# Ordering of the last batch's softmax normalisation on the vector engine in the attention stage, where the closing jobs are spread over several PSUM banks

A Trainium2 kernel in raw Bass, reviewed for correctness before it was run.

## The reference

~~~python
import numpy as np
import jax
import jax.numpy as jnp
def _softmax(x, axis=-1):
    return jax.nn.softmax(x, axis=axis)
def _gelu(x):
    return jax.nn.gelu(x, approximate=True)
def _silu(x):
    return jax.nn.silu(x)
def _sigmoid(x):
    return jax.nn.sigmoid(x)
def _layernorm(x, axis=-1, eps=1e-05):
    m = jnp.mean(x, axis=axis, keepdims=True)
    v = jnp.var(x, axis=axis, keepdims=True)
    return (x - m) / jnp.sqrt(v + eps)
def _scatter_add(tgt, idx, src, axis=0):
    return tgt.at[idx].add(src)
def _segment_sum(src, seg, n):
    return jax.ops.segment_sum(src, seg, n)
kernel_name = 'mk_macaron_d2_jaxref_r8_5c6e75'
def setup_inputs(seed: int=0):
    np.random.seed(seed)
    _w = jnp.asarray
    def _L0_attn_setup():
        import jax, jax.numpy as jnp
        import numpy as np
        key = jax.random.key(seed)
        ks = jax.random.split(key, 6)
        Bsz, S, H, N = (4, 512, 128, 32)
        return {'x': jax.random.normal(ks[0], (Bsz, S, H), jnp.float32), 'A': jax.random.normal(ks[1], (N, N), jnp.float32) * 0.01, 'Bm': jax.random.normal(ks[2], (N, N), jnp.float32) * 0.01, 'C': jax.random.normal(ks[3], (H, N), jnp.float32) * 0.01, 'D': jnp.full((H,), 0.01, jnp.float32), 'W_in': jax.random.normal(ks[4], (N, H), jnp.float32) / np.sqrt(H).astype(np.float32), 'b_in': jnp.zeros((N,), jnp.float32)}
    _L0_attn_in = _L0_attn_setup()
    def _L0_ffn_setup():
        import jax, jax.numpy as jnp
        import numpy as np
        B, S, H, E, DFF = (4, 512, 128, 8, 512)
        key = jax.random.key(seed)
        k0, k1, k2, k3 = jax.random.split(key, 4)
        hidden_states = jax.random.normal(k0, (B, S, H), dtype=jnp.float32)
        gate_w = jax.random.normal(k1, (E, H), dtype=jnp.float32) * 0.02
        w1 = jax.random.normal(k2, (E, H, DFF), dtype=jnp.float32) * 0.02
        b1 = jnp.zeros((E, DFF), dtype=jnp.float32)
        w2 = jax.random.normal(k3, (E, DFF, H), dtype=jnp.float32) * 0.02
        b2 = jnp.zeros((E, H), dtype=jnp.float32)
        return {'hidden_states': hidden_states, 'gate_w': gate_w, 'w1': w1, 'b1': b1, 'w2': w2, 'b2': b2}
    _L0_ffn_in = _L0_ffn_setup()
    def _L1_attn_setup():
        import jax, jax.numpy as jnp
        import numpy as np
        N_HEADS = 16
        ROPE_BASE = 10000.0
        def _rope_tables(seq_len, d_head, dtype):
            inv_freq = 1.0 / ROPE_BASE ** (jnp.arange(0, d_head, 2, dtype=jnp.float32) / d_head)
            t = jnp.arange(seq_len, dtype=jnp.float32)
            freqs = t[:, None] * inv_freq[None, :]
            return (jnp.cos(freqs).astype(dtype), jnp.sin(freqs).astype(dtype))
        def _apply_rope(x, cos, sin):
            half = x.shape[-1] // 2
            x1, x2 = (x[..., :half], x[..., half:])
            return jnp.concatenate([x1 * cos - x2 * sin, x2 * cos + x1 * sin], axis=-1)
        key = jax.random.key(seed)
        k1, k2, k3 = jax.random.split(key, 3)
        d_model = 128
        x = jax.random.normal(k1, (2, 256, d_model), dtype=jnp.float32)
        w_qkv = jax.random.normal(k2, (d_model, 3 * d_model), dtype=jnp.float32) * d_model ** (-0.5)
        w_out = jax.random.normal(k3, (d_model, d_model), dtype=jnp.float32) * d_model ** (-0.5)
        return {'x': x, 'w_qkv': w_qkv, 'w_out': w_out}
    _L1_attn_in = _L1_attn_setup()
    def _L1_ffn_setup():
        import jax, jax.numpy as jnp
        import numpy as np
        LN_EPS = 1e-05
        NORM_EPS = 1e-12
        def _layernorm(x, gamma, beta):
            mu = x.mean(axis=-1, keepdims=True)
            var = ((x - mu) ** 2).mean(axis=-1, keepdims=True)
            return (x - mu) * jax.lax.rsqrt(var + LN_EPS) * gamma + beta
        def _l2norm(x, axis):
            n = jnp.sqrt((x ** 2).sum(axis=axis, keepdims=True))
            return x / jnp.maximum(n, NORM_EPS)
        key = jax.random.key(seed)
        ks = jax.random.split(key, 4)
        B, N, D, E, S, H = (64, 32, 128, 16, 16, 32)
        x = jax.random.normal(ks[0], (B, N, D), dtype=jnp.float32)
        mu = jax.random.normal(ks[1], (D, E, S), dtype=jnp.float32) / np.sqrt(D)
        w1 = jax.random.normal(ks[2], (E, D, H), dtype=jnp.float32) * np.sqrt(2.0 / D)
        w2 = jax.random.normal(ks[3], (E, H, D), dtype=jnp.float32) * np.sqrt(2.0 / (H + D))
        return {'x': x, 'ln_gamma': jnp.ones((D,), jnp.float32), 'ln_beta': jnp.zeros((D,), jnp.float32), 'mu': mu, 'scale': jnp.ones((1,), jnp.float32), 'w1': w1, 'b1': jnp.zeros((E, H), jnp.float32), 'w2': w2, 'b2': jnp.zeros((E, D), jnp.float32)}
    _L1_ffn_in = _L1_ffn_setup()
    _d = {'L0_attn_x': _L0_attn_in['x'], 'L0_attn_A': _L0_attn_in['A'], 'L0_attn_Bm': _L0_attn_in['Bm'], 'L0_attn_C': _L0_attn_in['C'], 'L0_attn_D': _L0_attn_in['D'], 'L0_attn_W_in': _L0_attn_in['W_in'], 'L0_attn_b_in': _L0_attn_in['b_in'], 'L0_ffn_gate_w': _L0_ffn_in['gate_w'], 'L0_ffn_w1': _L0_ffn_in['w1'], 'L0_ffn_b1': _L0_ffn_in['b1'], 'L0_ffn_w2': _L0_ffn_in['w2'], 'L0_ffn_b2': _L0_ffn_in['b2'], 'L1_attn_w_qkv': _L1_attn_in['w_qkv'], 'L1_attn_w_out': _L1_attn_in['w_out'], 'L1_ffn_ln_gamma': _L1_ffn_in['ln_gamma'], 'L1_ffn_ln_beta': _L1_ffn_in['ln_beta'], 'L1_ffn_mu': _L1_ffn_in['mu'], 'L1_ffn_scale': _L1_ffn_in['scale'], 'L1_ffn_w1': _L1_ffn_in['w1'], 'L1_ffn_b1': _L1_ffn_in['b1'], 'L1_ffn_w2': _L1_ffn_in['w2'], 'L1_ffn_b2': _L1_ffn_in['b2']}
    _x0 = _d['L0_attn_x']
    _d['L0_attn_x'] = jax.random.normal(jax.random.fold_in(jax.random.key(seed), 1), (8, 512, 128), dtype=_x0.dtype)
    del _x0
    return _d
def reference(L0_attn_x, L0_attn_A, L0_attn_Bm, L0_attn_C, L0_attn_D, L0_attn_W_in, L0_attn_b_in, L0_ffn_gate_w, L0_ffn_w1, L0_ffn_b1, L0_ffn_w2, L0_ffn_b2, L1_attn_w_qkv, L1_attn_w_out, L1_ffn_ln_gamma, L1_ffn_ln_beta, L1_ffn_mu, L1_ffn_scale, L1_ffn_w1, L1_ffn_b1, L1_ffn_w2, L1_ffn_b2):
    def _L0_attn_ref(x, A, Bm, C, D, W_in, b_in):
        import jax, jax.numpy as jnp
        import numpy as np
        u = jnp.einsum('bsh,nh->bsn', x, W_in) + b_in
        uB = jnp.einsum('bsn,mn->bsm', u, Bm)
        def step(h, uB_t):
            h = h @ A + uB_t
            return (h, h)
        h0 = jnp.zeros((x.shape[0], A.shape[0]), x.dtype)
        _, hs = jax.lax.scan(step, h0, jnp.swapaxes(uB, 0, 1))
        hs = jnp.swapaxes(hs, 0, 1)
        return jnp.einsum('bsn,hn->bsh', hs, C) + D
    def _L0_ffn_ref(hidden_states, gate_w, w1, b1, w2, b2):
        import jax, jax.numpy as jnp
        import numpy as np
        B, S, H, E, DFF = (4, 512, 128, 8, 512)
        b, s, h = hidden_states.shape
        x = hidden_states.reshape(-1, h)
        gate_logits = x @ gate_w.T
        gate_probs = jax.nn.softmax(gate_logits, axis=-1)
        expert_idx = jnp.argmax(gate_probs, axis=-1)
        expert_w = jnp.take_along_axis(gate_probs, expert_idx[:, None], axis=1)[:, 0]
        out = jnp.zeros_like(x)
        n_experts = w1.shape[0]
        for e in range(n_experts):
            ye = jax.nn.relu(x @ w1[e] + b1[e]) @ w2[e] + b2[e]
            sel = (expert_idx == e)[:, None]
            out = out + jnp.where(sel, ye * expert_w[:, None], 0.0)
        return out.reshape(b, s, h)
    def _L1_attn_ref(x, w_qkv, w_out):
        import jax, jax.numpy as jnp
        import numpy as np
        N_HEADS = 16
        ROPE_BASE = 10000.0
        def _rope_tables(seq_len, d_head, dtype):
            inv_freq = 1.0 / ROPE_BASE ** (jnp.arange(0, d_head, 2, dtype=jnp.float32) / d_head)
            t = jnp.arange(seq_len, dtype=jnp.float32)
            freqs = t[:, None] * inv_freq[None, :]
            return (jnp.cos(freqs).astype(dtype), jnp.sin(freqs).astype(dtype))
        def _apply_rope(x, cos, sin):
            half = x.shape[-1] // 2
            x1, x2 = (x[..., :half], x[..., half:])
            return jnp.concatenate([x1 * cos - x2 * sin, x2 * cos + x1 * sin], axis=-1)
        B, S, D = x.shape
        H = N_HEADS
        dh = D // H
        scale = dh ** (-0.5)
        qkv = x @ w_qkv
        q, k, v = jnp.split(qkv, 3, axis=-1)
        def to_heads(t):
            return t.reshape(B, S, H, dh).transpose(0, 2, 1, 3)
        q, k, v = (to_heads(q), to_heads(k), to_heads(v))
        cos, sin = _rope_tables(S, dh, x.dtype)
        q = _apply_rope(q, cos, sin)
        k = _apply_rope(k, cos, sin)
        scores = jnp.einsum('bhqd,bhkd->bhqk', q, k) * scale
        causal = jnp.tril(jnp.ones((S, S), dtype=bool))
        scores = jnp.where(causal, scores, jnp.finfo(scores.dtype).min)
        attn = jax.nn.softmax(scores, axis=-1)
        out = jnp.einsum('bhqk,bhkd->bhqd', attn, v)
        out = out.transpose(0, 2, 1, 3).reshape(B, S, D)
        return out @ w_out
    def _L1_ffn_ref(x, ln_gamma, ln_beta, mu, scale, w1, b1, w2, b2):
        import jax, jax.numpy as jnp
        import numpy as np
        LN_EPS = 1e-05
        NORM_EPS = 1e-12
        def _layernorm(x, gamma, beta):
            mu = x.mean(axis=-1, keepdims=True)
            var = ((x - mu) ** 2).mean(axis=-1, keepdims=True)
            return (x - mu) * jax.lax.rsqrt(var + LN_EPS) * gamma + beta
        def _l2norm(x, axis):
            n = jnp.sqrt((x ** 2).sum(axis=axis, keepdims=True))
            return x / jnp.maximum(n, NORM_EPS)
        B, N, D = x.shape
        _, E, S = mu.shape
        xn = _layernorm(x, ln_gamma, ln_beta)
        x_unit = _l2norm(xn, axis=-1)
        mu_unit = _l2norm(mu, axis=0)
        logits = jnp.einsum('bnd,des->bnes', x_unit * scale, mu_unit)
        dispatch = jax.nn.softmax(logits, axis=1)
        combine = jax.nn.softmax(logits.reshape(B, N, E * S), axis=-1).reshape(B, N, E, S)
        slot_in = jnp.einsum('bnd,bnes->besd', xn, dispatch)
        h = jax.nn.gelu(jnp.einsum('besd,edh->besh', slot_in, w1) + b1[None, :, None, :], approximate=False)
        slot_out = jnp.einsum('besh,ehd->besd', h, w2) + b2[None, :, None, :]
        out = jnp.einsum('besd,bnes->bnd', slot_out, combine)
        return out
    x = L0_attn_x
    x = x + 0.5 * _L0_ffn_ref(_layernorm(x, axis=-1), L0_ffn_gate_w, L0_ffn_w1, L0_ffn_b1, L0_ffn_w2, L0_ffn_b2)
    x = x + _L0_attn_ref(_layernorm(x, axis=-1), L0_attn_A, L0_attn_Bm, L0_attn_C, L0_attn_D, L0_attn_W_in, L0_attn_b_in)
    x = x + 0.5 * _L0_ffn_ref(_layernorm(x, axis=-1), L0_ffn_gate_w, L0_ffn_w1, L0_ffn_b1, L0_ffn_w2, L0_ffn_b2)
    x = x + 0.5 * _L1_ffn_ref(_layernorm(x, axis=-1), L1_ffn_ln_gamma, L1_ffn_ln_beta, L1_ffn_mu, L1_ffn_scale, L1_ffn_w1, L1_ffn_b1, L1_ffn_w2, L1_ffn_b2)
    x = x + _L1_attn_ref(_layernorm(x, axis=-1), L1_attn_w_qkv, L1_attn_w_out)
    x = x + 0.5 * _L1_ffn_ref(_layernorm(x, axis=-1), L1_ffn_ln_gamma, L1_ffn_ln_beta, L1_ffn_mu, L1_ffn_scale, L1_ffn_w1, L1_ffn_b1, L1_ffn_w2, L1_ffn_b2)
    return x
_drawn_inputs = setup_inputs
def setup_inputs(seed=0):
    import zlib
    import numpy as np
    out = dict(_drawn_inputs(seed))
    spreads = {'L0_attn_D': (0.009999999776482582, 0.6),
     'L0_attn_b_in': (0.0, 0.8),
     'L0_ffn_b1': (0.0, 0.8),
     'L0_ffn_b2': (0.0, 0.426),
     'L1_ffn_ln_gamma': (1.0, 0.6),
     'L1_ffn_ln_beta': (0.0, 0.661),
     'L1_ffn_b1': (0.0, 0.8),
     'L1_ffn_b2': (0.0, 0.946)}
    factors = {'L0_attn_A': 8.0,
     'L0_attn_Bm': 8.0,
     'L0_attn_C': 8.0,
     'L0_attn_W_in': 8.0,
     'L0_ffn_w1': 5.046,
     'L0_ffn_w2': 3.909,
     'L1_ffn_mu': 28.151,
     'L1_ffn_w1': 4.048,
     'L1_ffn_w2': 3.497}
    for name, (base, spread) in spreads.items():
        noise = np.random.default_rng([zlib.crc32(name.encode()), seed]).standard_normal(out[name].shape)
        drawn = base * np.exp(spread * noise) if base else spread * noise
        out[name] = jnp.asarray(drawn.astype(out[name].dtype))
    for name, factor in factors.items():
        out[name] = (out[name] * factor).astype(out[name].dtype)
    return out
~~~

## The kernel before

This version failed with a data race:

~~~text
RaceCondition: Single-core race (core 0)
WRITE(o_den) without proper synchronization with prior op READ(o_den) which is DVE instruction #2382, but this WRITE is only synchronized with DVE instructions through #2381.
Prior Instruction I-6628 : DVE TensorTensor wait:S[a4_steps]>=29 out=[dt.float32@arena2_set+9216:[[10752, 128], [8, 8], [64, 2], [1, 8]]] in=[dt.float32@psum_set+3584:[[4096, 128], [32, 16], [1, 8]], dt.float32@o_den_set:[[16, 128], [1, 16], [0, 8]]] op=AluOpType.mult  update:S[a4_misc_read]++1
Current Instruction I-6630 : DVE Reciprocal wait:S[a4_misc_mm]>=108 out=[dt.float32@o_den_set:[[16, 128], [1, 16]]] in=[dt.float32@psum_set+8:[[4096, 128], [32, 16]]]  update:S[a4_steps]++1
~~~

Parts that the change does not touch are left out, as marked.

~~~python
from contextlib import ExitStack
import concourse.bass as bass
import numpy as np
from concourse import mybir
F32 = mybir.dt.float32
BF16 = mybir.dt.bfloat16
I32 = mybir.dt.int32
ALU = mybir.AluOpType
ACT = mybir.ActivationFunctionType
AX = mybir.AxisListType
P = 128
B, S, D = 8, 512, 128
T = B * S // P
TB = S // P
N = 32
NJ = P // N
LEVELS = 9
E, F = 8, 512
FC = F // P
ROWS = T + E - 1
ME, MS, MH = 16, 16, 32
SLOTS = ME * MS
MG = P // MH
H, DH = 16, 8
Q_PART, K_PART = (0, 0, 1, 0, 2, 1), (0, 1, 0, 2, 0, 1)
STACK = DH * len(Q_PART)
E_AT = (0, 512, 1024, 896)
E_LEN = 1280
BIG = 1e30
MINUS_ONES = float(np.array([0xBF80BF80], np.uint32).view(np.float32)[0])
STACKS = 4
AHEAD = 6
NOWHERE = 8192
EPS = 1e-5
C_ID, C_EM, C_TILE, C_TCOL, C_P1, C_TRI, C_IOTA, C_ONE = 0, 128, 384, 423, 455, 456, 584, 712
C_ALL = C_ONE + 256
R_COS, R_SIN, R_MQ, R_ALL = 0, S, 2 * S, 3 * S
# ... lines 38 to 78 left out
def build(nc, a, consts, rotary, out, xhat_dram, yrow_dram, stages="fsf"):
    ctx = ExitStack()
    with ctx:
        def sb(name, shape, dt=F32):
            return ctx.enter_context(nc.sbuf_tensor(name, shape, dt))
        def sem(name):
            return ctx.enter_context(nc.semaphore(name))
        psum = ctx.enter_context(nc.psum_tensor("psum", [P, 8 * 512], F32))
# ... lines 87 to 114 left out
        BN = E * D // P
# ... lines 116 to 330 left out
        MIXW = 16 * (5 + 2 * MG + ME)
# ... lines 332 to 347 left out
        GT = 8
        GROUPS = T // GT
# ... lines 350 to 398 left out
        SHARED = GROUPS // 2
        BY_SCALAR, BY_VECTOR = T - TB * (GROUPS - SHARED), TB * (GROUPS - SHARED)
# ... lines 401 to 419 left out
        def normalise_scalar(act, n, s, at, stored=None, stored_at=None):
            def tiles(g):
                act.wait_ge(ready_sem, GROUPS * n + g + 1)
                for r in range(GT if g < SHARED else TB):
                    if r % TB == 0 and g:
                        act.wait_ge(s["turned"], at["turned"] + GT * g - TB + r)
                        if stored is not None:
# ... lines 427 to 438 left out
        FFN_COUNTS = dict(v=0, normed=BY_SCALAR, normed_v=BY_VECTOR, turned=T, xT_ready=B, gated=B, log_ready=1, exp_ready=1,
                          one_ready=1, ranked=1, hot_ready=T, tile_ready=1, inverted=1, rows_ready=1, expert_ready=1, g_turned=ROWS,
                          xgT=ROWS, h_mm=ROWS, h_out=ROWS, h_turned=ROWS, hT_ready=ROWS, y_mm=ROWS, y_ready=ROWS)
        RING_COUNTS = dict(stored=[16 * 4] * 2, gathered=[16 * len(range(i, ROWS, AHEAD)) for i in range(AHEAD)],
# ... lines 443 to 446 left out
        def ffn(n):
# ... lines 448 to 563 left out
            def scalar(act):
                normalise_scalar(act, n, s, at, stored, at["stored"])
                act.wait_ge(s["one_ready"], at["one_ready"] + 1)
                nc.scalar.activation(r_log[:], r_exp[:], ACT.Exp).then_inc(s["exp_ready"], 1)
                if n == 0 and "s" in stages:
                    scan_setup_scalar(act)
                if n == early:
# ... lines 571 to 586 left out
            def tensor(pe):
# ... lines 588 to 604 left out
                pe.matmul(bank[3][:, 256:512], ones_bf[:], one_hot, start=True, stop=True).then_inc(s["ranked"], 1)
                if n == 0 and "s" in stages:
                    scan_setup_tensor(pe)
                    powers_tensor(pe, range(1, LEVELS - 2))
# ... lines 609 to 614 left out
                last.then_inc(s["inverted"], 1)
                if n == 0 and "s" in stages:
                    powers_tensor(pe, range(LEVELS - 2, LEVELS))
                pe.wait_ge(s["rows_ready"], at["rows_ready"] + 1)
# ... lines 619 to 755 left out
        BY_ACT = 6
        MIX_COUNTS = dict(v=0, centered=GROUPS * BY_ACT, centered_v=GROUPS * (GT - BY_ACT), scaled=B, xn=B, squared=T, norm_sqrt=2, unit_ready=2, unit=B, turned=T,
# ... lines 758 to 762 left out
        def mix(n):
# ... lines 764 to 770 left out
            def vector(dve):
                chain = Chain(dve, s["v"], chains["m"])
                if early < 0 and n == stages.index("m"):
                    slots_unit_first(dve)
                    slots_unit_last(dve, chain)
# ... lines 776 to 850 left out
            Y_BANK = (6, 0, 1, 4)
# ... lines 852 to 872 left out
            def scalar(act):
# ... lines 874 to 923 left out
                centre(GROUPS - 1)
                if early < 0 and n == stages.index("m"):
                    slots_unit_scalar(act)
                squares(0)
# ... lines 928 to 946 left out
            def tensor(pe):
                if early < 0 and n == stages.index("m"):
                    slots_unit_tensor(pe)
                if n == stages.index("m"):
# ... lines 951 to 1054 left out
        def attention(n):
            s = {k: sem(f"a{n}_{k}") for k in (
                "normed misc_mm misc_read max_mm max_read exp_mm lower_mm "
                "prob masked values sums_mm sums_read m_steps m_rows steps set_up".split())}
            turned_in = [sem(f"a{n}_turned_in{i}") for i in range(2)]
# ... lines 1060 to 1063 left out
            HALF, QUARTER = H // 2, H // 4
            BODIES = range(-1, B + 2)
            STACK_DMAS = 16 * 2 * len(Q_PART)
            LAG = 12
            JOBS = {i: [] for i in BODIES}
# ... lines 1069 to 1076 left out
                JOBS[b] += [(6, "v", b), (9, "m0", b)]
                JOBS[b + 1].append((1, "m1", b))
                JOBS[b + 2] += [(2, "n0", b), (3, "n1", b), (4, "n2", b), (5, "n3", b), (7, "to", b), (8, "wo", b)]
            for i in BODIES:
                JOBS[i].sort()
            ORDER = {}
            for i in BODIES:
                for slot, step, b in JOBS[i]:
                    ORDER[step, b] = len(ORDER)
            def jobs_at(i, hh):
                return [(step, b, ORDER[step, b]) for slot, step, b in JOBS[i] if slot == hh]
            def maxing(i):
                return 0 <= i < B
            def exp_at(i, hh):
                at = H * i + hh - LAG
                return divmod(at, H) if 0 <= at < H * B else None
            def misc_bank(m):
                first_tail = ORDER["n0", B - 1]
                if m < 6:
                    return (7, 2, 3, 4, 5, 2)[m]
                return bank_at_tail[m - first_tail] if m >= first_tail else 7
            SUM_AT = {(1, 2): (0,), (2, 1): (1,), (3, 1): (2, 3)}
            MAX_UNITS = ((3,), (2, 0), (1,))
            N_UNITS = H + H // 2
            PAIRS = H // 2
            def max_head(hh):
                return 1 - hh % 2, hh // 2
            def exp_head(hh):
                return hh % 2, hh // 2
            bank_at_tail = (7, 0, 1, 2, 3, 4)
            def group_of(i, hh):
                at = (H * i + hh - LAG) // 4 - 1
                return divmod(at, TB) if 0 <= at < TB * B else None
            def tensor(pe):
                pe.wait_ge(att_w, 1)
                def job(step, b, m):
                    to = bank[misc_bank(m)]
                    if 1 <= m < 5:
                        pe.wait_ge(s["misc_read"], 1)
                    elif m == ORDER["n1", B - 1]:
                        pe.wait_ge(s["max_read"], 3 * H * B)
                    elif m and not ORDER["n1", B - 1] < m < ORDER["to", B - 1]:
                        pe.wait_ge(s["misc_read"], m)
                    if step == "xt":
                        for k in range(TB):
                            pe.wait_ge(s["normed"], TB * b + k + 1)
                            last = pe.transpose(to[:, k * P:k * P + P], xh[:, 4 * (b % 2) + k, :], ident)
                    elif step[0] in "ps":
                        w = wqk if step[0] == "p" else wqk_turned
                        last = pe.matmul(to[:], w[:, int(step[1]), :], xT[:, b % 2, :], start=True, stop=True)
                    elif step == "v":
                        for k in range(TB):
                            last = pe.matmul(to[:, k * P:k * P + P], xT[:, b % 2, k * P:k * P + P], wqkv[:, 2 * D:], start=True, stop=True)
                    elif step[0] == "m":
                        half = int(step[1])
                        pe.wait_ge(s["m_steps"], 4 * (2 * b + half + 1))
                        for k in range(TB):
                            last = pe.transpose(to[0:3 * HALF, :].bitcast(BF16)[:, k * P:k * P + P],
                                                m_cut[:, half, k].rearrange("p a c h -> p (a c h)"), ident_bf[:])
                    elif step[0] == "n":
                        pe.wait_ge(s["sums_read"], TB * (b + 1))
                        k = int(step[1])
                        for g in range(TB):
                            last = pe.transpose(to[:, g * P:g * P + P], o_t[b % 2][:, g, k * P:k * P + P], ident)
                    elif step == "to":
                        for k in range(TB):
                            last = pe.transpose(to[:, k * P:k * P + P], o_tok[:, k, :], ident)
                    elif step == "wo":
                        for k in range(TB):
                            last = pe.matmul(to[:, k * P:k * P + P], o_hd[:, k * P:k * P + P], wout[:], start=True, stop=True)
                    last.then_inc(s["misc_mm"], 1)
                def maxima(b, hh, unit, k, last):
                    number = 3 * (H * b + hh) + unit
                    to = bank[number % 2]
                    a, h = max_head(hh)
                    rows = slice(64 * a, 64 * a + STACK)
                    col = 3 * P if k == 0 else 0
                    if k == MAX_UNITS[unit][0] and number >= 2:
                        pe.wait_ge(s["max_read"], number - 1)
                    mm = pe.matmul(to[:, col:col + (k + 1) * P], q_stack[b % STACKS][rows, h, k * P:k * P + P],
                                   k_stack[b % STACKS][rows, h, 0:(k + 1) * P], start=True, stop=True)
                    if last:
                        mm.then_inc(s["max_mm"], 1)
                def exponents(b, hh, k, last):
                    a, h = exp_head(hh)
                    if k == 2:
                        number = N_UNITS * b + 3 * (hh // 2) + 2
                        to = bank[2 + 2 * (number % 2)][:, 2 * P * a:2 * P * a + 2 * P]
                        first = a == 0
                    else:
                        number = N_UNITS * b + 3 * (hh // 2) + hh % 2
                        b0 = 2 + 2 * (number % 2)
                        to = {0: bank[b0][:], 1: bank[b0 + 1][:, 0:3 * P], 3: bank[b0 + 1][:, 3 * P:]}[k]
                        first = k == 0
                    if first and number >= 2:
                        pe.wait_ge(s["prob"], number - 1)
                    if k == 2 and a == 1:
                        pe.wait_ge(s["lower_mm"], PAIRS * b + hh // 2 + 1)
                    rows = slice(64 * a, 64 * a + STACK + 3)
                    mm = pe.matmul(to, k_stack[b % STACKS][rows, h, k * P:k * P + P], q_stack[b % STACKS][rows, h, k * P:], start=True, stop=True)
                    if k == 2 and a == 0:
                        mm.then_inc(s["lower_mm"], 1)
                    if last:
                        mm.then_inc(s["exp_mm"], 1)
                def sums(b, g, blocks):
                    number = TB * b + g
                    if blocks[0] == 0:
                        pe.wait_ge(s["masked"], PAIRS * b + 2 * g + 2)
                        pe.wait_ge(s["values"], b + 1)
                        if number:
                            pe.wait_ge(s["sums_read"], number)
                    for k in blocks:
                        for j in range(4):
                            a, h = exp_head(4 * g + j)
                            last = pe.matmul(bank[6][32 * j:32 * j + 32, k * P:], v_aug[b % 2][:, k, HALF * a + h, :],
                                             prob_e[g % 2][:, j, E_AT[k]:E_AT[k] + S - k * P], start=(k == 0), stop=(k == TB - 1))
                    if blocks[-1] == TB - 1:
                        last.then_inc(s["sums_mm"], 1)
                def side(i, hh, turn):
                    found = group_of(i, hh)
                    if found and (hh % 4, turn) in SUM_AT:
                        sums(*found, SUM_AT[hh % 4, turn])
                    if turn == (1 if hh % 2 == 0 else 2):
                        for step, b, m in jobs_at(i, hh):
                            job(step, b, m)
                for i in BODIES:
                    if maxing(i):
                        for m in range(2):
                            pe.wait_ge(stack_in[m], STACK_DMAS * (i + 1))
                    for hh in range(H):
                        mx, ex = maxing(i), exp_at(i, hh)
                        if ex:
                            eb, eh = ex
                            if eh % HALF == 0:
                                pe.wait_ge(m_in[eh // HALF], 32 * (eb + 1))
                            exponents(eb, eh, 0, False)
                        if mx:
                            maxima(i, hh, 0, 3, True)
                        if ex:
                            exponents(eb, eh, 1, False)
                        side(i, hh, 0)
                        if mx:
                            maxima(i, hh, 1, 2, False)
                        if ex and eh % 2:
                            exponents(eb, eh - 1, 2, False)
                        if ex:
                            exponents(eb, eh, 3, True)
                        if mx:
                            maxima(i, hh, 1, 0, True)
                        side(i, hh, 1)
                        if mx:
                            maxima(i, hh, 2, 1, True)
                        if ex and eh % 2:
                            exponents(eb, eh, 2, True)
                        side(i, hh, 2)
            def vector(dve):
                steps = Chain(dve, s["steps"])
                def row_maxima(b, hh, after_unit):
                    a, h = max_head(hh)
                    head = HALF * a + h
                    for unit, blocks in enumerate(MAX_UNITS):
                        number = 3 * (H * b + hh) + unit
                        frm = bank[number % 2]
                        dve.wait_ge(s["max_mm"], number + 1)
                        if number >= 2:
                            dve.wait_ge(s["max_read"], number - 1)
                        for k in blocks:
                            col = 3 * P if k == 0 else 0
                            n_keys = (k + 1) * P
                            last = nc.vector.tensor_tensor_reduce(masked_scores[:, number % 2, col:col + n_keys], frm[:, col:col + n_keys], mask[:, S - n_keys:],
                                                                  1.0, -3e38, ALU.add, ALU.max, row_max[:, b % 2, k, head:head + 1])
                        last.then_inc(s["max_read"], 1)
                        after_unit(unit)
                def cut_maxima(b, half, step):
                    m_steps = Chain(dve, s["m_steps"], 4 * (2 * b + half) + step)
                    v = row_max[:, b % 2].rearrange("p k (a h) -> p k a h", a=2)[:, :, :, QUARTER * half:QUARTER * half + QUARTER]
                    c = [m_cut[:, half, :, :, r, :] for r in range(3)]
                    if step == 0:
                        dve.wait_ge(s["max_read"], 3 * (H * b + HALF * half + HALF))
                        m_steps.mark(nc.vector.tensor_copy(c[0], v))
                    elif step == 1:
                        m_steps.sync()
                        m_steps.mark(nc.vector.tensor_tensor(m_left[:], v, c[0], ALU.subtract))
                    elif step == 2:
                        m_steps.sync()
                        m_steps.mark(nc.vector.tensor_copy(c[1], m_left[:]))
                    else:
                        m_steps.sync()
                        m_steps.mark(nc.vector.tensor_tensor(c[2], m_left[:], c[1], ALU.subtract))
                def job(step, b, m):
                    if step[0] == "s":
                        r = int(step[1])
                        dve.wait_ge(s["misc_mm"], m + 1)
                        if b:
                            dve.wait_ge(turned_in[r], 6 * b)
                        nc.vector.tensor_tensor(swapped[:, r, :], bank[misc_bank(m)][:], sin, ALU.mult).then_inc(sines[r], 1)
                        dve.wait_ge(sines[r], b + 1)
                        dve.sem_inc(s["misc_read"], 1)
                    elif step[0] == "n":
                        k = int(step[1])
                        dve.wait_ge(s["misc_mm"], m + 1)
                        got = bank[misc_bank(m)][:].rearrange("p (g j c) -> p g j c", g=TB, c=32)
                        steps(nc.vector.reciprocal(o_den[:], got[:, :, :, DH].rearrange("p g j -> p (g j)")))
                        to = o_tok[:, k, :].rearrange("p (a h c) -> p h a c", a=2, c=DH)
                        nc.vector.tensor_tensor(to, got[:, :, :, 0:DH].rearrange("p g (h a) c -> p (g h) a c", a=2),
                                                o_den[:].rearrange("p (h a) -> p h a", a=2).unsqueeze(3).to_broadcast([P, HALF, 2, DH]),
                                                ALU.mult).then_inc(s["misc_read"], 1)
                    elif step == "wo":
                        dve.wait_ge(s["misc_mm"], m + 1)
                        tiles = x[:, TB * b:TB * b + TB, :]
                        nc.vector.tensor_tensor(tiles, tiles, bank[misc_bank(m)][:].rearrange("p (k d) -> p k d", k=TB), ALU.add).then_inc(x_done[n + 1], TB)
                        dve.wait_ge(x_done[n + 1], TB * (b + 1))
                        dve.sem_inc(s["misc_read"], 1)
                for step, b, m in [found for hh in range(H) for found in jobs_at(-1, hh)]:
                    job(step, b, m)
                rotate(dve, nc.vector, 0, 0, 0, 6)
                for i in BODIES[1:]:
                    for hh in range(H):
                        if (i, hh) == (B, 9):
                            for g in range(GROUPS - 1):
                                stats_after(dve, n + 1, g)
                        def after_unit(unit):
                            if hh == HALF:
                                cut_maxima(i, 0, unit + 1)
                            elif hh == 0 and i:
                                cut_maxima(i - 1, 1, unit + 1)
                        if maxing(i):
                            row_maxima(i, hh, after_unit)
                            if hh % HALF == HALF - 1:
                                cut_maxima(i, hh // HALF, 0)
                        elif hh == 0 and maxing(i - 1):
                            for unit in range(3):
                                after_unit(unit)
                        for step, b, m in jobs_at(i, hh):
                            job(step, b, m)
                stats_after(dve, n + 1, GROUPS - 1)
            def scalar(act):
                def normalise(b):
                    if b >= 2:
                        act.wait_ge(s["misc_mm"], ORDER["xt", b - 2] + 1)
                    if b == 2:
                        act.wait_ge(ready_sem, GROUPS * n + GROUPS)
                    for k in range(TB):
                        t = TB * b + k
                        nc.scalar.activation(xh[:, TB * (b % 2) + k, :], x[:, t, :], ACT.Identity, bias=shift_by[:, t:t + 1],
                                             scale=rstd[:, t:t + 1]).then_inc(s["normed"], 1)
                def exponentials(b, g, unit, hh):
                    number = N_UNITS * b + unit
                    act.wait_ge(s["exp_mm"], number + 1)
                    j = hh % 4
                    if unit % 3 < 2:
                        frm = psum_pair[number % 2]
                        to = prob_e[g % 2][:, j, 0:2 * S]
                    else:
                        frm = bank[2 + 2 * (number % 2)][:].rearrange("p (h c) -> p h c", h=2)
                        to = prob_e[g % 2][:, j - 1:j + 1, E_AT[2]:E_AT[2] + 2 * P]
                    nc.scalar.activation(to, frm, ACT.Exp, scale=DH ** -0.5).then_inc(s["prob"], 1)
                def job(step, b, m):
                    if step == "xt":
                        act.wait_ge(s["misc_mm"], m + 1)
                        nc.scalar.copy(xT[:, b % 2, :], bank[misc_bank(m)][:]).then_inc(s["misc_read"], 1)
                    elif step[0] == "p":
                        r = int(step[1])
                        act.wait_ge(s["misc_mm"], m + 1)
                        if b:
                            act.wait_ge(turned_in[r], 6 * b)
                        nc.scalar.copy(raw[:, r, :], bank[misc_bank(m)][:]).then_inc(raw_in[r], 1)
                        act.wait_ge(raw_in[r], b + 1)
                        act.sem_inc(s["misc_read"], 1)
                    elif step[0] == "m":
                        half = int(step[1])
                        act.wait_ge(s["misc_mm"], m + 1)
                        if b:
                            act.wait_ge(m_in[half], 32 * b)
                        nc.scalar.copy(m_rows[:, half, :], bank[misc_bank(m)][0:3 * HALF, :].bitcast(BF16)[:, 0:S]).then_inc(s["m_rows"], 1)
                        act.wait_ge(s["m_rows"], 2 * b + half + 1)
                        act.sem_inc(s["misc_read"], 1)
                    elif step == "v":
                        act.wait_ge(s["misc_mm"], m + 1)
                        act.wait_ge(s["set_up"], SET_UP)
                        nc.scalar.copy(v_aug[b % 2][:, :, :, 0:DH], bank[misc_bank(m)][:].rearrange("p (k h d) -> p k h d", k=TB, h=H)).then_inc(s["values"], 1)
                        act.wait_ge(s["values"], b + 1)
                        act.sem_inc(s["misc_read"], 1)
                    elif step == "to":
                        act.wait_ge(s["misc_mm"], m + 1)
                        nc.scalar.copy(o_hd[:], bank[misc_bank(m)][:]).then_inc(s["misc_read"], 1)
                stats_root(act, n, 0)
                stats_root(act, n, 1)
                act.wait_ge(ready_sem, GROUPS * n + 1)
                normalise(0)
                normalise(1)
                for g in range(2, GROUPS):
                    stats_root(act, n, g)
                for i in BODIES:
                    for hh in range(H):
                        if (i, hh) == (0, 0):
                            for part in range(3):
                                stack_part(act, 0, 1, part)
                        if (i, hh) == (B, 12):
                            for g in range(GROUPS - 1):
                                stats_root(act, n + 1, g)
                        if hh == 8 and i >= 0 and i + 2 < B:
                            normalise(i + 2)
                        if exp_at(i, hh):
                            eb, eh = exp_at(i, hh)
                            g = eh // 4
                            group = TB * eb + g
                            if eh % 4 == 0 and group >= 2:
                                act.wait_ge(s["sums_mm"], group - 1)
                            exponentials(eb, g, 3 * (eh // 2) + eh % 2, eh)
                            if eh % 2:
                                exponentials(eb, g, 3 * (eh // 2) + 2, eh)
                        if hh % 4 == 3 and group_of(i, hh):
                            b, g = group_of(i, hh)
                            act.wait_ge(s["sums_mm"], TB * b + g + 1)
                            nc.scalar.copy(o_t[b % 2][:, g, :], bank[6][:]).then_inc(s["sums_read"], 1)
                        for step, b, m in jobs_at(i, hh):
                            job(step, b, m)
            SET_UP = 6
            def gpsimd(pool):
                if n and stages[n - 1] == "m":
                    pool.wait_ge(mix_sems["h_mm"], MG * stages[:n].count("m"))
                elif n:
                    pool.wait_ge(x_done[n], T)
                pool.wait_ge(zeroed, 2)
                setup = Chain(pool, s["set_up"])
                for rows in (slice(32, 64), slice(96, 128)):
                    setup(pool.memset(arena2[rows, 0:2048 * STACKS], MINUS_ONES))
                for i in range(2):
                    setup(pool.memset(v_aug[i][:], 0.0))
                    setup(pool.memset(v_aug[i][:, :, :, DH:DH + 1], 1.0))
                def causal(b, pair):
                    pool.wait_ge(s["prob"], N_UNITS * b + 3 * pair + 3)
                    g, j = pair // 2, 2 * (pair % 2)
                    for head in (j, j + 1):
                        blocks = prob_e[g % 2][:, head, 0:E_AT[2] + P].rearrange("p (k c) -> p k c", c=P)[:, 0:9:4, :]
                        pool.affine_select(blocks, blocks, pattern=[[0, 3], [1, P]], compare_op=ALU.is_ge, fill=0.0,
                                           base=0, channel_multiplier=-1)
                    short = prob_e[g % 2][:, j:j + 2, E_AT[3]:E_AT[3] + P]
                    pool.affine_select(short, short, pattern=[[0, 2], [1, P]], compare_op=ALU.is_ge, fill=0.0,
                                       base=0, channel_multiplier=-1).then_inc(s["masked"], 1)
                rotate(pool, pool, 0, 1, 0, 6)
                for m in range(2):
                    rotate(pool, pool, 1, m, 0, 6)
                for i in range(B + 1):
                    keys_next = 1 if i >= 1 and i + 1 < B else 0
                    if i:
                        causal(i - 1, 1)
                    if keys_next:
                        rotate(pool, pool, i + 1, 1, 0, 2)
                    if i:
                        causal(i - 1, 2)
                    if keys_next:
                        rotate(pool, pool, i + 1, 1, 2, 4)
                    if i:
                        causal(i - 1, 3)
                    if keys_next:
                        rotate(pool, pool, i + 1, 1, 4, 6)
                    if i:
                        for pair in range(4, PAIRS):
                            causal(i - 1, pair)
                    if i + 2 < B:
                        rotate(pool, pool, i + 2, 0, 0, 3)
                    if i < B:
                        causal(i, 0)
                    if i + 2 < B:
                        rotate(pool, pool, i + 2, 0, 3, 6)
            def rotate(engine, issue, b, m, first, last):
                part = [cut[:, m, r, :] for r in range(3)]
                v, w = raw[:, m, :], swapped[:, m, :]
                for op in range(first, last):
                    if op:
                        engine.wait_ge(turned_in[m], 6 * b + op)
                    if op == 0:
                        engine.wait_ge(raw_in[m], b + 1)
                        issue.tensor_tensor(v, v, cos, ALU.mult).then_inc(turned_in[m], 1)
                    elif op == 1:
                        engine.wait_ge(sines[m], b + 1)
                        if b:
                            engine.wait_ge(stack_in[m], STACK_DMAS * b)
                        issue.tensor_tensor(part[0], v, w, ALU.add).then_inc(turned_in[m], 1)
                    elif op == 2:
                        issue.tensor_tensor(v, v, w, ALU.add).then_inc(turned_in[m], 1)
                    elif op == 3:
                        issue.tensor_tensor(part[1], v, part[0], ALU.subtract).then_inc(turned_in[m], 1)
                    elif op == 4:
                        issue.tensor_tensor(v, v, part[0], ALU.subtract).then_inc(turned_in[m], 1)
                    else:
                        issue.tensor_tensor(part[2], v, part[1], ALU.subtract).then_inc(turned_in[m], 1)
            PART_READY = (2, 4, 6)
            def stack_part(engine, b, m, part):
                engine.wait_ge(turned_in[m], 6 * b + PART_READY[part])
                if part == 0 and b >= STACKS:
                    engine.wait_ge(s["exp_mm"], N_UNITS * (b - STACKS + 1))
                to, parts = ((q_stack, Q_PART), (k_stack, K_PART))[m]
                for r in range(len(parts)):
                    if parts[r] == part:
                        for a in range(2):
                            engine.dma_start(to[b % STACKS][64 * a + DH * r:64 * a + DH * r + DH, :, :],
                                             cut[64 * a:64 * a + 64, m, part, :]).then_inc(stack_in[m], 16)
            def sync(sp):
# ... lines 1478 to 1488 left out
                for i in BODIES[1:]:
                    if 1 <= i <= B:
                        maximum(i - 1, 1)
                    if i >= 1 and i + 1 < B:
                        for part in range(3):
                            stack_part(sp, i + 1, 1, part)
# ... lines 1495 to 1535 left out
STAGES = "fsfmam"
def kernel(**inputs):
# ... lines 1538 to 1543 left out
    ap = {k: nc.dram_tensor(k, v.shape, F32, kind="ExternalInput").ap() for k, v in arrays.items()}
    out = nc.dram_tensor("out", (B, S, D), F32, kind="ExternalOutput").ap()
    xhat_dram = nc.dram_tensor("xhat_rows", (B * S, D), F32).ap()
    yrow_dram = nc.dram_tensor("result_rows", (B * S, D), F32).ap()
# ... lines 1548 to 1550 left out
~~~

## The change

In the last batch, the head-output transposes n0 to n3 go to separate PSUM banks, so the tensor engine need not wait for each one to be read before it writes the next. The vector engine divides each transposed block by its softmax denominator, using one shared reciprocal tile, `o_den`. The change makes each of the last batch's blocks after the first wait until the previous block's multiply has completed, counted on `misc_read`, before it overwrites `o_den`. Earlier batches keep the ordering they get through the tensor engine's own waits.

~~~diff
--- before.py
+++ after.py
@@ -1273,8 +1273,10 @@
                         dve.wait_ge(sines[r], b + 1)
                         dve.sem_inc(s["misc_read"], 1)
                     elif step[0] == "n":
                         k = int(step[1])
+                        if b == B - 1 and k:
+                            dve.wait_ge(s["misc_read"], m)
                         dve.wait_ge(s["misc_mm"], m + 1)
                         got = bank[misc_bank(m)][:].rearrange("p (g j c) -> p g j c", g=TB, c=32)
                         steps(nc.vector.reciprocal(o_den[:], got[:, :, :, DH].rearrange("p g j -> p (g j)")))
                         to = o_tok[:, k, :].rearrange("p (a h c) -> p h a c", a=2, c=DH)
~~~

## The check

The check is the build for the chip, then a run in the instruction-level simulator with its race detector on. The run must end, and the outputs must be finite and agree with the reference within bounds. The ways it can end:

A. it passes
B. a data race: two accesses to the same memory (SBUF, PSUM or DRAM) that nothing orders, a PSUM bank conflict among them
C. a semaphore race: a wait that different increments can meet, or an increment or clear that is not ordered with a wait and can change what the wait sees
D. deadlock or hang: instructions wait on each other for ever, whether the build finds the cycle, the simulator stops, or the run times out
E. NaN or inf turns up in an output or on the way
F. wrong values: finite, but they differ from the reference by more than the check allows
G. a read of memory that was never written or still holds another tile's data, or an access out of bounds
H. the build refuses the kernel: no space, an operand or instruction that the hardware rules do not allow, or a check of the builder such as low-precision accumulation
I. the chip stops the program with an error

## The review, before the run

**`o_den`, the reported hazard.** Each n job writes it with `reciprocal(o_den[:], ...)` and reads it in the multiply that ends `.then_inc(s["misc_read"], 1)`. The write-to-read order comes from `steps(...)`; the report shows the multiply waiting on `steps >= 29`.

The read-to-next-write order used to come through PE, which waits for `misc_read >= m` before job m. The tail exempts n1 (it waits on `max_read`) and n2 and n3 (no such wait), so `misc_mm` says nothing about the previous multiply.

**Numbers.** The visible steps plus xt, two p and two s make 14 jobs per batch, hence 112 over eight batches. The last six are n0=106, n1=107, n2=108, n3=109, to=110, wo=111. The reported `misc_mm >= 108` matches n1, and `steps >= 29` is 7*4+1, n0 of batch 7.

**Does the new wait name the right increment?** Every branch raises `misc_read` exactly once per job.
- PE waits for `misc_read >= 106` before n0, so jobs 0 to 105 are already counted.
- n0's multiply makes 107, n1's 108 and n2's 109. The new waits ask for 107, 108 and 109.
- Nothing else can supply those counts early. The next ACT increment belongs to `to`, which needs `misc_mm >= 111`, and PE issues that job only after `misc_read >= 110`.

So each wait is met only by the preceding multiply, and no semaphore race arises.

**k = 0 and earlier batches.** n0 of batch 7 follows PE's wait for 106, which covers n3 of batch 6. For b < 7, PE's `misc_read >= m` still orders n1 to n3. The guard `b == B - 1 and k` covers exactly the exempt jobs.

**Deadlock.** DVE waits on its own earlier instruction and on jobs already counted. PE does not need n1 read in order to issue n2 or n3. No cycle. Self-waits of this kind already occur, for example `dve.wait_ge(s["max_read"], number - 1)`.

**Tail PSUM banks (7, 0, 1, 2, 3, 4).**
- n0 in bank 7: PE's `misc_read >= 106` covers wo of batch 6.
- n1 and n2 in banks 0 and 1: `max_read >= 3*H*B` = 384 covers every maxima read, and PE keeps that knowledge for n2.
- n3 in bank 2: the last exponentials give `prob` = 192. The pool's last `causal` waits for 24*7+21+3 = 192, and its `masked` count of 64 gates the last sums, which PE has passed.
- `to` in bank 3 and wo in bank 4: the same chain clears the exponentials, and PE also waits for 110 and 111.
- PE and DVE are in different banks while they overlap, so the PSUM page's collision rule on bank and quadrant is respected.

**`o_tok`, `o_hd`, `o_t`.** n jobs write disjoint slices `o_tok[:, k, :]`. `to` reads them after 110, and batch 6's `to` is covered by `misc_mm`. `o_hd` is rewritten after `misc_mm >= 111`, past wo of batch 6. `o_t` is read after `sums_read >= 32`.

**Shapes and numerics.** No operand or value changes. The build gets only extra waits, and two waits before one DVE instruction already appear in the s job.

**Least trusted place.** The crossing from this attention stage into the last mix. The earlier run stopped before it, and the mix bank assignments are mostly not shown. PE enters the mix knowing the reads of banks 0 to 3 through `misc_read >= 111`, but not DVE's read of bank 4 by wo. An early mix write to bank 4 gated only by ACT's centring would race.

DVE's centring of groups 2 and 3 follows wo in program order, and each group needs its two DVE tiles. That would leave groups 0 and 1 exposed. The unverified outputs are a smaller risk.

Chances: A 83%, B 9%, C 1%, D 2%, E 0.5%, F 3%, G 0.5%, H 0.5%, I 0.5%.

Forecast: A.

## The result

The version passed the check. It also gave the right result on a Trainium2 chip.

## Why

**The place that failed before.** The earlier run decides the cause. The READ came from offset 3584 of `psum`, which is 7 * 512, so bank 7. The WRITE's reciprocal read offset 8, which is column `DH` of bank 0.

The steps give 14 jobs per batch, so the last six of 112 are n0 = 106 up to wo = 111. `bank_at_tail = (7, 0, 1, 2, 3, 4)` puts n0 in bank 7 and n1 in bank 0. The WRITE's wait `misc_mm >= 108` is m + 1 for m = 107, which is n1. So n1's reciprocal overwrote `o_den` while no wait ordered it after n0's multiply.

**Why only there.** Up to n0 of the last batch, the tensor engine's `pe.wait_ge(s["misc_read"], m)` carries the order. The transpose of job m starts only after job m - 1 has been read, and the reciprocal waits for that transpose. The 28 reciprocals of batches 0 to 6 raised no report.

In the tail, n1 takes the `max_read` branch. n2 and n3 fall inside the range that `not ORDER["n1", B - 1] < m < ORDER["to", B - 1]` excludes, so they do not wait on `misc_read`. The reciprocal's chain does not help: it orders the multiply after its own reciprocal, but not the next reciprocal after the multiply.

**What orders it now.** `if b == B - 1 and k:` selects n1, n2 and n3, exactly the n jobs without the tensor engine's `misc_read` wait. They wait for 107, 108 and 109. The multiplies of n0, n1 and n2 raise `misc_read` to those values through `.then_inc(s["misc_read"], 1)`.

n0's transpose already required 106. The next increment after n3's comes from `to`, whose transposes require 110. So no other engine can supply these counts, and the wait has one possible meaning.

**No hang.** In code order, each holder, the previous multiply, stands before its waiter, the next reciprocal, on the same engine. The multiply does not depend on anything behind the wait.

**Banks.** n1 takes bank 0 after `max_read` reaches 3 * 16 * 8 = 384, and n2 takes bank 1 on the same knowledge. n3, `to` and wo take banks 2, 3 and 4. The last exponentials there are covered by the chain from `prob` 192 through `masked` 64 and the last sums to `sums_read` 32, which n0's transpose awaits.

**Variants of the change (not run).**
- `m - 1` as the bound would cover only the multiply before the previous one, and the race would stay.
- `m + 1` would make the vector engine wait for its own later increment, which is a hang.
- A wait placed after the reciprocal, or a wait on `steps`, would leave the overwrite unordered.
- Dropping either half of the guard should be harmless, because the tensor engine already requires those counts before the transpose that each added job awaits.

**What is not settled.** The earlier run reported only the n0 to n1 pair, so the need for the waits at n2 and n3 follows from the code alone. The passing run reported no race at the crossing into the last mix. The lines that order bank 4 there are left out, so the reason cannot be given.

## On a chip

This version also gave the right result on a Trainium2 chip, so nothing is left open for that run. Whether the unordered overwrite would have spoiled numbers on a chip is not shown: the Trainium skill's page "VectorE: DVE Perf Modes" measures stale data for a same-engine read after a write without a semaphore, not for a write after a read.

## The review in hindsight

The forecast was right. The step that decided it was the match of three sets: the jobs the tensor engine exempts, the jobs the guard selects, and the counts 107, 108 and 109 that only the preceding multiplies can supply. Naming the next possible foreign increment, that of `to` behind 110, closed the semaphore race as well.

The review identified the failing pair from semaphore values, "The reported `misc_mm >= 108` matches n1, and `steps >= 29` is 7*4+1". The printed offsets 3584 and 8 name banks 7 and 0 directly. Bank 7 fits the earlier n jobs too, but `misc_bank` gives bank 0 only to n1 of the last batch. That confirms the job numbering without relying on the count of jobs per batch, part of which stands in lines left out.

The remaining doubt, bank 4 on entry to the mix, was fairly marked as unproven. The run found no race there.

## What to carry to other kernels

When one producer's wait is dropped so that work can spread over several banks, list everything else that wait was ordering. A single scratch tile on the consumer's side can depend on it although its own lines never mention it. When restoring the order, match the guard to the exempted trips, and show with numbers that the awaited count can come only from the intended reader.
